# A change to a kernel

A Trainium2 kernel in raw Bass. Each change is traced through the code before it is run; then its result is given, and at the end why.

## The inputs

From the reference program:

~~~python
kernel_name = 'mk_dlrm_tower_d1_rec_r8_bdb8f2'
~~~

The reference program's inputs, by name, type and shape:

~~~text
dense_ctx: float32 [1024, 16]
ids: int32 [1024, 24]
tbl_0: float32 [125000, 16]
tbl_1: float32 [1000, 16]
tbl_2: float32 [1000, 16]
tbl_3: float32 [1000, 16]
tbl_4: float32 [1250, 16]
tbl_5: float32 [12500, 16]
tbl_6: float32 [1250, 16]
tbl_7: float32 [12500, 16]
tbl_8: float32 [125000, 16]
tbl_9: float32 [1250, 16]
tbl_10: float32 [1000, 16]
tbl_11: float32 [12500, 16]
tbl_12: float32 [12500, 16]
tbl_13: float32 [1000, 16]
tbl_14: float32 [12500, 16]
tbl_15: float32 [1250, 16]
tbl_16: float32 [1000, 16]
tbl_17: float32 [1250, 16]
tbl_18: float32 [125000, 16]
tbl_19: float32 [12500, 16]
tbl_20: float32 [125000, 16]
tbl_21: float32 [1250, 16]
tbl_22: float32 [12500, 16]
tbl_23: float32 [1000, 16]
W_top1: float32 [208, 512]
b_top1: float32 [512]
W_top2: float32 [512, 256]
b_top2: float32 [256]
W_top3: float32 [256, 1]
L0_rec_W0: float32 [576, 64]
L0_rec_W1: float32 [1536, 64]
L0_rec_W2: float32 [1536, 64]
~~~

## The kernel

This version passes the check below. Lines that stand in the diff are not repeated here, as marked.

~~~python
from contextlib import ExitStack
import numpy as np
import concourse.bass as bass
from concourse import mybir
F32 = mybir.dt.float32
F32R = mybir.dt.float32r
I32 = mybir.dt.int32
ALU = mybir.AluOpType
ACT = mybir.ActivationFunctionType
P = 128
BATCH, FEATURES, DIM, HIDDEN = 1024, 24, 16, 64
TILES = BATCH // P
CHUNK = 512
PAIR = 2 * CHUNK
COLUMNS = DIM * P
FB, HB = 8, 16
NI, NJ = FEATURES // FB, HIDDEN // HB
RING = 4
GROUP = P // DIM
GROUPS = P // GROUP
BATCHES = 4
# ... lines 22 to 28 stand in the diff
def dlrm_cin_tower(nc, ids, tables, w0, w0_mirror, w1, w2, top1, top1_bias, top2, top2_bias, top3,
                   dense_t, identity, select_h, same_sample, out):
    with ExitStack() as ctx:
        def sb(name, shape, dtype=F32):
            return ctx.enter_context(nc.sbuf_tensor(name, shape, dtype))
        def ps(name, shape):
            return ctx.enter_context(nc.psum_tensor(name, shape, F32))
        def sem(name):
            return ctx.enter_context(nc.semaphore(name))
        x0_rows = nc.dram_tensor("x0_rows", [TILES, (FEATURES + FB) * DIM, P], F32, kind="Internal").ap()
        x0_groups = nc.dram_tensor("x0_groups", [TILES, P, DIM, FEATURES], F32, kind="Internal").ap()
        x0_f = x0_rows.rearrange("s (f d) b -> s f (d b)", d=DIM)
        ids_all = sb("ids_all", [P, TILES, FEATURES], I32)
        ids_tile = sb("ids_tile", [P, FEATURES], I32)
        embedded = sb("embedded", [P, FEATURES * DIM])
        x0_t = sb("x0_t", [P, NI, P])
        x0_by_f = sb("x0_by_f", [P, 2, NI, PAIR])
        x0_by_g = sb("x0_by_g", [P, 2, NI, PAIR])
        x1_split = sb("x1_split", [P, 2, PAIR], F32R)
        products = sb("products", [P, RING, NI, PAIR])
        embedded_df = sb("embedded_df", [P, DIM, FEATURES])
        x2 = sb("x2", [HIDDEN, P, DIM])
# ... lines 51 to 62 stand in the diff
        top1_z1_dense = sb("top1_z1_dense", [HIDDEN + N_DENSE, TOP1])
        top1_z23 = sb("top1_z23", [P, TOP1])
        top2_sb = sb("top2_sb", [P, M1, TOP2])
        top3_sb = sb("top3_sb", [P, M2])
        bias1 = sb("bias1", [P, M1])
        bias2 = sb("bias2", [P, M2])
# ... lines 69 to 83 stand in the diff
        gathered = [sem(f"gathered_{i}") for i in range(NI)]
        x0_transposed = sem("x0_transposed")
        x0_t_copied = sem("x0_t_copied")
        x0_permuted = sem("x0_permuted")
        x0_stored = sem("x0_stored")
        by_f_loaded = [sem("by_f_loaded_0"), sem("by_f_loaded_1")]
        by_g_loaded = [sem("by_g_loaded_0"), sem("by_g_loaded_1")]
        x0_grouped = sem("x0_grouped")
        w0_ready = sem("w0_ready")
        select_ready = sem("select_ready")
        squares_made = sem("squares_made")
        x1_made = sem("x1_made")
        x1_high = sem("x1_high")
        x1_low = sem("x1_low")
        x1_spread = sem("x1_spread")
        products_made = sem("products_made")
        products_used = sem("products_used")
        x2_copied = sem("x2_copied")
        block_ready = sem("block_ready")
# ... lines 103 to 133 stand in the diff
        def _(sp):
            sp.dma_start(ids_all[:], ids.rearrange("s p f -> p s f")).then_inc(ids_loaded, 16)
            for dst, src in (
                (ident[:], identity), (w0_sb[:], w0), (w0_mirror_sb, w0_mirror),
                (select_f32, select_h), (w1_sb[:], w1), (sample_mask[:], same_sample),
                (w2_sb[:], w2), (top1_z1_dense[0:HIDDEN, :], top1[0:HIDDEN, :]),
                (top1_z23[:], top1[HIDDEN:3 * HIDDEN, :]),
                (top1_z1_dense[HIDDEN:, :], top1[3 * HIDDEN:, :]),
                (top2_sb[:], top2.rearrange("(k p) n -> p k n", p=P)), (top3_sb[:], top3),
                (bias1[:], top1_bias), (bias2[:], top2_bias), (z1_dense[HIDDEN:, :], dense_t),
            ):
                sp.dma_start(dst, src).then_inc(loaded, 16)
            def load_by_f(s, c, i):
                sp.dma_start(x0_by_f[:, c, i, :],
                             x0_f[s, FB * i:FB * i + FB, c * PAIR:(c + 1) * PAIR].unsqueeze(0)
                             .broadcast_to([HB, FB, PAIR])).then_inc(by_f_loaded[c], 16)
            def load_by_g(s, c, i):
                sp.dma_start(x0_by_g[:, c, i, :],
                             x0_f[s, FB * i:FB * i + HB, c * PAIR:(c + 1) * PAIR].unsqueeze(1)
                             .broadcast_to([HB, FB, PAIR])).then_inc(by_g_loaded[c], 16)
            for i in range(NI):
                sp.wait_ge(x0_t_copied, i + 1)
                sp.dma_start(x0_rows[0, i * P:(i + 1) * P, :], x0_t[:, i, :]).then_inc(x0_stored, 16)
                if i == 0:
                    sp.dma_start(x0_rows[0, FEATURES * DIM:, :], x0_t[:, 0, :]).then_inc(x0_stored, 16)
                sp.wait_ge(x0_stored, 32 + 16 * i)
                load_by_f(0, 0, i)
                if i >= 1:
                    load_by_g(0, 0, i - 1)
            load_by_g(0, 0, NI - 1)
            for i in range(NI):
                load_by_f(0, 1, i)
                load_by_g(0, 1, i)
            sp.wait_ge(x0_permuted, 1)
            sp.dma_start(x0_groups[0], embedded_df[:]).then_inc(x0_stored, 16)
            with sp.Fori(1, TILES) as s:
                sp.wait_ge(x0_t_copied, s + NI)
                sp.dma_start(x0_rows[s, 0:FEATURES * DIM, :].rearrange("(i p) b -> p i b", p=P),
                             x0_t[:]).then_inc(x0_stored, 16)
                sp.dma_start(x0_rows[s, FEATURES * DIM:, :], x0_t[:, 0, :]).then_inc(x0_stored, 16)
                sp.wait_ge(x0_permuted, s + 1)
                sp.dma_start(x0_groups[s], embedded_df[:]).then_inc(x0_stored, 16)
                sp.wait_ge(x0_stored, 48 * s + 80)
                for c in range(2):
                    sp.wait_ge(x1_made, 2 * s - 1 + c)
                    for i in range(NI):
                        load_by_g(s, c, i)
                    sp.wait_ge(products_made, 8 * s - 4 + 4 * c)
                    for i in range(NI):
                        load_by_f(s, c, i)
        @block.gpsimd
        def _(pool):
            def copy_ids(s):
                nc.gpsimd.tensor_copy(ids_tile[:], ids_all[:, s, :]).then_inc(ids_ready, 1)
                pool.wait_ge(ids_ready, s + 1)
                pool.sem_inc(pool_passed, 1)
            def gather(features):
                for f in features:
                    nc.gpsimd.indirect_dma_start(
                        out=embedded[:, f * DIM:(f + 1) * DIM], out_offset=None, in_=tables[f],
                        in_offset=bass.IndirectOffsetOnAxis(ap=ids_tile[:, f:f + 1], axis=0),
                    ).then_inc(gathered[f // FB], 16)
            def sum_d(s, c):
                part = x1_split[:, c, :].bitcast(F32)
# ... lines 198 to 204 stand in the diff
                                        ALU.add).then_inc(z1_step, 1)
                pool.wait_ge(z1_step, done + 1)
                nc.gpsimd.tensor_tensor(z1_a[:, 0:2 * P], z1_a[:, 0:2 * P], z1_a[:, 2 * P:4 * P],
                                        ALU.add).then_inc(z1_step, 1)
                pool.wait_ge(z1_step, done + 2)
                if c == 0:
                    nc.gpsimd.tensor_tensor(total, z1_a[:, 0:P], z1_a[:, P:2 * P],
                                            ALU.add).then_inc(z1_step, 1)
                else:
                    nc.gpsimd.tensor_tensor(z1_a[:, 0:P], z1_a[:, 0:P], z1_a[:, P:2 * P],
# ... lines 215 to 220 stand in the diff
            gather(range(FEATURES))
            pool.wait_ge(x0_transposed, NI)
            pool.wait_ge(x0_permuted, 1)
            copy_ids(1)
            gather(range(FEATURES))
            sum_d(0, 0)
            with pool.Fori(1, TILES - 1) as s:
                pool.wait_ge(x0_transposed, s + NI)
                pool.wait_ge(x0_permuted, s + 1)
                copy_ids(s + 1)
                gather(range(half))
                sum_d(s - 1, 1)
                gather(range(half, FEATURES))
                sum_d(s, 0)
            sum_d(TILES - 2, 1)
            sum_d(TILES - 1, 0)
            sum_d(TILES - 1, 1)
        @block.tensor
        def _(pe):
            def transpose_x0(s):
                for i in range(NI):
                    pe.wait_ge(gathered[i], 16 * FB * s + 16 * FB)
                    mm = nc.tensor.transpose(x1_ps[:, i * P:(i + 1) * P], embedded[:, i * P:(i + 1) * P], ident[:])
                mm.then_inc(x0_transposed, 1)
            def layer1(s, c):
                pe.wait_ge(squares_made, 2 * s + c + 1)
                for i in range(NI):
                    for u in range(2):
                        mm = nc.tensor.matmul(x1_ps[u * HIDDEN:(u + 1) * HIDDEN, :], w0_sb[:, i, :],
                                              x0_by_g[:, c, i, u * CHUNK:(u + 1) * CHUNK],
                                              start=(i == 0), stop=(i == NI - 1))
                mm.then_inc(x1_made, 1)
            def spread_x1(s, c, j):
                n = 8 * s + 4 * c + j
                if not (isinstance(s, int) and n < 2):
                    pe.wait_ge(products_made, n - 1)
                if j == 0:
                    pe.wait_ge(x1_high, 4 * s + 2 * c + 2)
                    pe.wait_ge(x1_low, 4 * s + 2 * c + 2)
                for u in range(2):
                    cols = slice(u * CHUNK, (u + 1) * CHUNK)
                    mm = nc.tensor.matmul(x1_by_h[:, j % 2, cols], select[:, j, :], x1_split[:, c, cols],
                                          start=True, stop=True)
                mm.then_inc(x1_spread, 1)
            def layer2(s, c, j):
                pe.wait_ge(products_made, 8 * s + 4 * c + j + 1)
                if j == 0 and not (isinstance(s, int) and 2 * s + c == 0):
                    pe.wait_ge(x2_copied, 4 * s + 2 * c)
                for i in range(NI):
                    for u in range(2):
                        mm = nc.tensor.matmul(x2_ps[u * HIDDEN:(u + 1) * HIDDEN, :], w1_sb[:, j, i, :],
                                              products[:, j % RING, i, u * CHUNK:(u + 1) * CHUNK],
                                              start=(j == 0 and i == 0), stop=(j == NJ - 1 and i == NI - 1))
                mm.then_inc(products_used, 1)
            def transpose_groups(bank, s, k):
                if k == 0:
                    pe.wait_ge(x2_copied, 4 * s + 4)
                pe.sem_inc(pe_passed, 1)
                columns = x2[:].rearrange("r (g b) d -> r g (b d)", b=GROUP)
                for n in range(PER_BATCH):
                    mm = nc.tensor.transpose(bank[:, n * HIDDEN:(n + 1) * HIDDEN],
                                             columns[:, k * PER_BATCH + n, :], ident[0:HIDDEN, 0:HIDDEN])
                return mm
            def interact_groups(bank, s, k):
                pe.wait_ge(block_ready, 8 * s + 9)
                for n in range(PER_BATCH):
                    g = k * PER_BATCH + n
                    nc.tensor.matmul(bank[0:HIDDEN, n * BLOCK:(n + 1) * BLOCK],
                                     grouped_x2[:, g, :], block_x0[:, g, 0:1 + HALF_F, :],
                                     start=True, stop=True)
                    mm = nc.tensor.matmul(bank[HIDDEN:P, n * BLOCK + GROUP:(n + 1) * BLOCK],
# ... lines 292 to 342 stand in the diff
                layer2(s, 0, 0)
                spread_x1(s, 0, 3)
                if not last:
                    pe.wait_ge(x0_t_copied, s + 1 + NI)
                layer1(s, 1)
                steps(s, 0)
                layer2(s, 0, 1)
# ... lines 350 to 375 stand in the diff
                nc.tensor.transpose(bank[:, 0:P], embedded[:, i * P:(i + 1) * P], ident[:]
                                    ).then_inc(x0_transposed, 1)
            pe.wait_ge(w0_ready, 1)
            pe.wait_ge(select_ready, 1)
            pe.wait_ge(x0_t_copied, NI)
            layer1(0, 0)
# ... lines 382 to 393 stand in the diff
                dve.wait_ge(by_f_loaded[c], 48 * s + 48)
                dve.wait_ge(by_g_loaded[c], 48 * s + 48)
                nc.vector.tensor_tensor(x0_by_g[:, c], x0_by_f[:, c], x0_by_g[:, c],
                                        ALU.mult).then_inc(squares_made, 1)
            def product(s, c, j):
                n = 8 * s + 4 * c + j
                dve.wait_ge(x1_spread, n + 1)
                if not (isinstance(s, int) and n < RING):
                    dve.wait_ge(products_used, n + 1 - RING)
                spread = x1_by_h[:, j % 2, :].unsqueeze(1).broadcast_to([P, NI, PAIR])
                nc.vector.tensor_tensor(products[:, j % RING], x0_by_f[:, c], spread,
                                        ALU.mult).then_inc(products_made, 1)
            def low_part(s, c):
                dve.wait_ge(x1_high, 4 * s + 2 * c + 2)
                for u in range(2):
                    here, there = slice(u * HIDDEN, (u + 1) * HIDDEN), slice((1 - u) * HIDDEN, (2 - u) * HIDDEN)
# ... lines 410 to 457 stand in the diff
                for i in range(NI):
                    act.wait_ge(gathered[i], 16 * FB * s + 16 * FB)
                act.wait_ge(x0_stored, 48 * s + 32)
                nc.scalar.activation(embedded_df[:], embedded[:].rearrange("p (f d) -> p d f", d=DIM),
                                     ACT.Copy).then_inc(x0_permuted, 1)
                act.wait_ge(x0_transposed, s + NI)
                nc.scalar.activation(x0_t[:], x1_ps[:, 0:NI * P].rearrange("p (i b) -> p i b", i=NI),
                                     ACT.Copy).then_inc(x0_t_copied, 1)
# ... lines 466 to 472 stand in the diff
                    nc.scalar.activation(x1_split[rows, c, cols], x1_ps[rows, :],
                                         ACT.Copy).then_inc(x1_high, 1)
# ... lines 475 to 481 stand in the diff
                                         x2_ps[u * HIDDEN:(u + 1) * HIDDEN, :].rearrange("r (d b) -> r d b", d=dims),
                                         ACT.Copy).then_inc(x2_copied, 1)
            def block_diagonal(s):
                act.wait_ge(x0_grouped, 16 * s + 16)
                for b in range(GROUP):
                    nc.scalar.activation(block_x0[:, :, 1:, b], grouped_x0[:], ACT.Copy,
                                         scale=sample_mask[:, b:b + 1]).then_inc(block_ready, 1)
            def load_groups(s, first=False):
                act.wait_ge(x0_stored, 48 * s + 80)
                if not first:
                    act.wait_ge(block_ready, 8 * s + 1)
                act.dma_start(grouped_x0[:], x0_groups[s].rearrange("(g b) d f -> (b d) g f", b=GROUP)
                              ).then_inc(x0_grouped, 16)
            def copy_groups(bank, s, k):
                return nc.scalar.activation(grouped_x2[:, k * PER_BATCH:(k + 1) * PER_BATCH, :],
                                            bank[:, 0:PER_BATCH * HIDDEN].rearrange(
# ... lines 498 to 565 stand in the diff
                                 ACT.Copy).then_inc(block_ready, 1)
            for i, bank in enumerate((x1_ps, x2_ps, group_ps[:, 0, :])):
                act.wait_ge(x0_transposed, i + 1)
                nc.scalar.activation(x0_t[:, i, :], bank[:, 0:P], ACT.Copy).then_inc(x0_t_copied, 1)
# ... lines 570 to 583 stand in the diff
    for j in range(NJ):
        for h in range(HB):
            select_h[:, HB * j + h, j, h, :] = 1.0
    same_sample = np.repeat(np.eye(GROUP, dtype=np.float32), DIM, axis=0)
    return identity, select_h.reshape(P, NJ, P), same_sample
def kernel(**inputs):
    import concourse.bacc as bacc
    from concourse.bass_utils import run_bass_kernel_spmd
    x = {k: np.asarray(v) for k, v in inputs.items()}
    identity, select_h, same_sample = constants()
    w0 = x["L0_rec_W0"].reshape(FEATURES, FEATURES, HIDDEN)
    w0_rows = np.stack([np.roll(w0, -FB * i, axis=1)[FB * i:FB * i + FB, 0:HB] for i in range(NI)])
    w0_back = np.stack([np.roll(w0, -FB * i, axis=0)[0:HB, FB * i:FB * i + FB] for i in range(NI)])
    w0_back[:, 0:FB] = 0.0
    arrays = {
        "ids": x["ids"].reshape(TILES, P, FEATURES),
        "w0": w0_rows.transpose(2, 1, 0, 3).reshape(P, NI, HIDDEN),
        "w0_mirror": w0_back.transpose(1, 2, 0, 3).reshape(P, NI, HIDDEN),
        "w1": x["L0_rec_W1"].reshape(NI, FB, NJ, HB, HIDDEN).transpose(3, 1, 2, 0, 4).reshape(P, NJ, NI, HIDDEN),
        "w2": x["L0_rec_W2"].reshape(2, HALF_F, HIDDEN, HIDDEN).transpose(0, 2, 1, 3).reshape(P, HALF_F, HIDDEN),
        "top1": x["W_top1"], "top1_bias": x["b_top1"].reshape(M1, P).T,
        "top2": x["W_top2"], "top2_bias": x["b_top2"].reshape(M2, P).T,
        "top3": x["W_top3"].reshape(M2, P).T, "dense_t": x["dense_ctx"].T,
        "identity": identity, "select_h": select_h, "same_sample": same_sample,
    }
    names = [f"tbl_{f}" for f in range(FEATURES)]
    arrays.update({n: x[n] for n in names})
    arrays = {f"in_{k}": np.ascontiguousarray(v) for k, v in arrays.items()}
    nc = bacc.Bacc("TRN2", target_bir_lowering=False, num_devices=1)
    aps = {k[3:]: nc.dram_tensor(k, v.shape, mybir.dt.from_np(v.dtype), kind="ExternalInput").ap()
           for k, v in arrays.items()}
    out = nc.dram_tensor("out_y", (BATCH, 1), F32, kind="ExternalOutput").ap()
    dlrm_cin_tower(nc, aps["ids"], [aps[n] for n in names], aps["w0"], aps["w0_mirror"], aps["w1"],
                   aps["w2"], aps["top1"], aps["top1_bias"], aps["top2"], aps["top2_bias"], aps["top3"],
                   aps["dense_t"], aps["identity"], aps["select_h"], aps["same_sample"], out)
    result = run_bass_kernel_spmd(nc, [arrays], core_ids=[0])
    return result.results[0]["out_y"]
~~~

## The check

Each version is built for the chip and then run in the instruction-level simulator with its race detector on. The run must end, and the outputs must be finite and agree with the reference within bounds. A version can fail by a data race, a semaphore race, a deadlock, NaN or inf, wrong values, a read of memory that it has not written, or a refusal by the build. The simulator fills memory that was never written with NaN and refuses most reads of bytes that still belong to an earlier tile.

## Change 1, to the kernel above

~~~diff
--- before.py
+++ after.py
@@ -22,7 +22,6 @@
 PER_BATCH = GROUPS // BATCHES
 HALF_F = FEATURES // 2
 BLOCK = (HALF_F + 1) * GROUP
-HALF = TILES // 2
 TOP1, TOP2 = 512, 256
 N_DENSE = 16
 M1, M2 = TOP1 // P, TOP2 // P
@@ -51,12 +50,13 @@
         grouped_x2 = sb("grouped_x2", [P, GROUPS, HIDDEN])
         grouped_x0 = sb("grouped_x0", [P, GROUPS, FEATURES])
         block_x0 = sb("block_x0", [P, GROUPS, 1 + FEATURES, GROUP])
-        inter = sb("inter", [P, HALF_F, CHUNK])
+        inter = sb("inter", [P, HALF_F, P])
         z23 = sb("z23", [P, BATCH])
         z1_a = sb("z1_a", [P, CHUNK])
         z1 = sb("z1", [P, BATCH])
         z1_dense = sb("z1_dense", [HIDDEN + N_DENSE, BATCH])
-        upper = sb("upper", [HIDDEN, CHUNK])
+        z1_upper = sb("z1_upper", [HIDDEN, P])
+        z3_upper = sb("z3_upper", [HIDDEN, P])
         w0_sb = sb("w0_sb", [P, NI, HIDDEN])
         w1_sb = sb("w1_sb", [P, NJ, NI, HIDDEN])
         w2_sb = sb("w2_sb", [P, HALF_F, HIDDEN])
@@ -69,15 +69,15 @@
         ident = sb("ident", [P, P])
         select = sb("select", [P, NJ, P], F32R)
         sample_mask = sb("sample_mask", [P, GROUP])
-        hidden1 = sb("hidden1", [P, M1, CHUNK])
-        hidden2 = sb("hidden2", [P, M2, CHUNK])
+        hidden1 = sb("hidden1", [P, M1, P])
+        hidden2 = sb("hidden2", [P, M2, P])
+        y_row = sb("y_row", [1, BATCH])
         x1_by_h = ps("x1_by_h", [P, 2, PAIR])
         x1_ps = ps("x1_ps", [P, CHUNK])
         x2_ps = ps("x2_ps", [P, CHUNK])
         group_ps = ps("group_ps", [P, 2, CHUNK])
-        select_f32 = hidden1[:, 0, :].rearrange("p (j q) -> p j q", j=NJ)
-        w0_mirror_sb = hidden2[:, 0, 0:NI * HIDDEN].rearrange("p (i o) -> p i o", i=NI)
-        y_row = hidden1[0:1, 0, :]
+        select_f32 = hidden1[:]
+        w0_mirror_sb = hidden2[:].rearrange("p m b -> p (m b)")[:, 0:NI * HIDDEN].rearrange("p (i o) -> p i o", i=NI)
         ids_loaded = sem("ids_loaded")
         loaded = sem("loaded")
         ids_ready = sem("ids_ready")
@@ -103,31 +103,21 @@
         z1_step = sem("z1_step")
         step_made = sem("step_made")
         step_copied = sem("step_copied")
-        z1_moved, z1_added = sem("z1_moved"), sem("z1_added")
         z3_moved, z3_added = sem("z3_moved"), sem("z3_added")
         stored = sem("stored")
         pe_passed, pool_passed = sem("pe_passed"), sem("pool_passed")
-        USUAL = (("T0", "T1"), ("T2", "T3"), ("I0",), ("I1",), ("I2",), ("I3",))
-        PLANS = {5: (("T0", "T1"), ("T2", "T3", "Z"), ("I0",), ("I1", "A0"), ("A1", "I2"), ("A2", "I3")),
-                 6: (("T0", "T1", "A3"), ("T2", "T3"), ("B0", "I0"), ("I1",), ("B1", "I2"), ("I3", "Y")),
-                 7: (("T0", "T1"), ("T2", "T3"), ("I0",), ("I1", "I2"), ("I3",), ()),
-                 8: (("T0", "T1", "T2", "T3", "I0", "I1", "I2", "I3",
-                      "Z", "A0", "A1", "A2", "A3", "B0", "B1", "Y"),)}
-        STEP = {}
-        for t in sorted(PLANS):
-            for name in (name for place in PLANS[t] for name in place):
-                STEP[t, name] = 2 * BATCHES * (min(PLANS) - 1) + len(STEP)
-        def step_number(t, name):
-            if (isinstance(t, int) and t in PLANS):
-                return STEP[t, name]
-            return 2 * BATCHES * (t - 1) + int(name[1]) + (BATCHES if name[0] == "I" else 0)
-        def step_bank(t, name):
-            number = step_number(t, name) if isinstance(t, int) else int(name[1])
-            return group_ps[:, number % 2, :]
-        def steps_at(t, place):
-            if isinstance(t, int) and t in PLANS:
-                return PLANS[t][place]
-            return () if isinstance(t, int) and t == 0 else USUAL[place]
+        PLACES = (("T0", "T1"), ("T2", "T3"), ("I0", "I1"), ("I2", "I3"), ("Z",),
+                  ("A0", "A1", "A2", "A3"), ("B0", "B1"), ("Y",))
+        STEPS = tuple(name for place in PLACES for name in place)
+        OFFSET = {name: n for n, name in enumerate(STEPS)}
+        def step_number(s, name):
+            return len(STEPS) * s + OFFSET[name]
+        end_banks = [group_ps[:, 0, :], group_ps[:, 1, :]] + [
+            x1_by_h[:, j, u * CHUNK:(u + 1) * CHUNK] for j in range(2) for u in range(2)]
+        def step_bank(s, name):
+            if isinstance(s, int) and s == TILES - 1:
+                return end_banks[OFFSET[name] % len(end_banks)]
+            return group_ps[:, OFFSET[name] % 2, :]
         LOADED = 16 * 15
         block = ctx.enter_context(nc.Block())
         @block.sync
@@ -198,7 +188,7 @@
                 total = z1[:, bass.ts(s, P)]
                 pool.wait_ge(x1_high, 4 * s + 2 * c + 2)
                 pool.wait_ge(x1_low, 4 * s + 2 * c + 2)
-                done = 7 * s + 3 * c
+                done = 9 * s + 3 * c
                 if not (isinstance(s, int) and s + c == 0):
                     pool.wait_ge(z1_step, done)
                 nc.gpsimd.tensor_tensor(z1_a[:], part[:, 0:CHUNK], part[:, CHUNK:PAIR],
@@ -215,6 +205,11 @@
                                             ALU.add).then_inc(z1_step, 1)
                     pool.wait_ge(z1_step, done + 3)
                     nc.gpsimd.tensor_tensor(total, total, z1_a[:, 0:P], ALU.add).then_inc(z1_step, 1)
+                    pool.wait_ge(z1_step, done + 4)
+                    nc.gpsimd.tensor_copy(z1_upper[:], z1[HIDDEN:P, bass.ts(s, P)]).then_inc(z1_step, 1)
+                    pool.wait_ge(z1_step, done + 5)
+                    nc.gpsimd.tensor_tensor(z1_dense[0:HIDDEN, bass.ts(s, P)], z1[0:HIDDEN, bass.ts(s, P)],
+                                            z1_upper[:], ALU.add).then_inc(z1_step, 1)
             half = FEATURES // 2
             pool.wait_ge(ids_loaded, 16)
             copy_ids(0)
@@ -292,51 +287,61 @@
                                           grouped_x2[:, g, :], block_x0[:, g, 1 + HALF_F:, :],
                                           start=True, stop=True)
                 return mm
-            def sum_z3(bank, u):
-                pe.wait_ge(step_copied, STEP[5 if u == 0 else 8, "Z"] + (1 if u == 0 else 2))
-                for t in range(HALF_F):
-                    half = t % 2
-                    mm = nc.tensor.matmul(bank[half * HIDDEN:(half + 1) * HIDDEN, :], w2_sb[:, t, :],
-                                          inter[:, t, :], start=(t < 2), stop=(t >= HALF_F - 2))
+            def sum_z3(bank):
+                for k in range(HALF_F):
+                    half = k % 2
+                    mm = nc.tensor.matmul(bank[half * HIDDEN:(half + 1) * HIDDEN, 0:P], w2_sb[:, k, :],
+                                          inter[:, k, :], start=(k < 2), stop=(k >= HALF_F - 2))
                 return mm
-            def mlp1(bank, u, m):
-                cols, units = slice(u * CHUNK, (u + 1) * CHUNK), slice(m * P, (m + 1) * P)
-                pe.wait_ge(z1_added, u + 1)
-                nc.tensor.matmul(bank, top1_z1_dense[:, units], z1_dense[:, cols], start=True, stop=False)
-                pe.wait_ge(z3_added, u + 1)
-                return nc.tensor.matmul(bank, top1_z23[:, units], z23[:, cols], start=False, stop=True)
-            def mlp2(bank, t, m):
-                pe.wait_ge(step_copied, STEP[t, "A3"] + 3)
+            def mlp1(bank, s, m):
+                cols, units = bass.ts(s, P), slice(m * P, (m + 1) * P)
+                if m == 0:
+                    pe.wait_ge(z1_step, 9 * s + 9)
+                    pe.wait_ge(z3_added, s + 1)
+                nc.tensor.matmul(bank[:, 0:P], top1_z1_dense[:, units], z1_dense[:, cols],
+                                 start=True, stop=False)
+                return nc.tensor.matmul(bank[:, 0:P], top1_z23[:, units], z23[:, cols],
+                                        start=False, stop=True)
+            def mlp2(bank, m):
                 for k in range(M1):
-                    mm = nc.tensor.matmul(bank, top2_sb[:, k, m * P:(m + 1) * P], hidden1[:, k, :],
+                    mm = nc.tensor.matmul(bank[:, 0:P], top2_sb[:, k, m * P:(m + 1) * P], hidden1[:, k, :],
                                           start=(k == 0), stop=(k == M1 - 1))
                 return mm
-            def mlp3(bank, t):
-                pe.wait_ge(step_copied, STEP[t, "B1"] + 3)
+            def mlp3(bank):
                 for k in range(M2):
-                    mm = nc.tensor.matmul(bank[0:1, :], top3_sb[:, k:k + 1], hidden2[:, k, :],
+                    mm = nc.tensor.matmul(bank[0:1, 0:P], top3_sb[:, k:k + 1], hidden2[:, k, :],
                                           start=(k == 0), stop=(k == M2 - 1))
                 return mm
-            def steps(t, place):
-                for name in steps_at(t, place):
-                    number, bank = step_number(t, name), step_bank(t, name)
-                    pe.wait_ge(step_copied, number + 1)
-                    if isinstance(t, int) and (t, "Z") in STEP and number == STEP[t, "Z"] + 2:
-                        pe.wait_ge(z3_added, 1 if t == 5 else 2)
-                    u, m = (1 if isinstance(t, int) and t == 8 else 0), int(name[1:] or 0)
-                    if name[0] == "T":
-                        mm = transpose_groups(bank, t - 1, m)
-                    elif name[0] == "I":
-                        mm = interact_groups(bank, t - 1, m)
-                    elif name == "Z":
-                        mm = sum_z3(bank, u)
-                    elif name[0] == "A":
-                        mm = mlp1(bank, u, m)
-                    elif name[0] == "B":
-                        mm = mlp2(bank, 8 if t == 8 else 6, m)
-                    else:
-                        mm = mlp3(bank, t)
-                    mm.then_inc(step_made, 1)
+            def step(s, name):
+                number, bank, m = step_number(s, name), step_bank(s, name), int(name[1:] or 0)
+                if isinstance(s, int) and s == TILES - 1:
+                    needed = {"I": f"T{m}", "Z": "I3", "B": "A3", "Y": "B1"}.get(name[0])
+                    copied = [step_number(s, needed) + 3] if needed else []
+                    if OFFSET[name] < 2:
+                        copied.append(number + 1)
+                    elif OFFSET[name] >= len(end_banks):
+                        copied.append(number - len(end_banks) + 3)
+                    if copied:
+                        pe.wait_ge(step_copied, max(copied))
+                else:
+                    pe.wait_ge(step_copied, number + (2 if name in ("Z", "B0", "Y") else 1))
+                if name[0] == "T":
+                    mm = transpose_groups(bank, s, m)
+                elif name[0] == "I":
+                    mm = interact_groups(bank, s, m)
+                elif name == "Z":
+                    mm = sum_z3(bank)
+                elif name[0] == "A":
+                    mm = mlp1(bank, s, m)
+                elif name[0] == "B":
+                    mm = mlp2(bank, m)
+                else:
+                    mm = mlp3(bank)
+                mm.then_inc(step_made, 1)
+            def steps(s, place):
+                if not (isinstance(s, int) and s == 0):
+                    for name in PLACES[place]:
+                        step(s - 1, name)
             def tile(s, last=False):
                 if not last:
                     transpose_x0(s + 1)
@@ -350,26 +355,30 @@
                 steps(s, 1)
                 spread_x1(s, 1, 0)
                 layer2(s, 0, 2)
+                steps(s, 2)
                 spread_x1(s, 1, 1)
                 layer2(s, 0, 3)
+                steps(s, 3)
                 spread_x1(s, 1, 2)
-                steps(s, 2)
                 layer2(s, 1, 0)
+                steps(s, 4)
                 spread_x1(s, 1, 3)
                 if not last:
                     layer1(s + 1, 0)
-                steps(s, 3)
                 layer2(s, 1, 1)
-                steps(s, 4)
+                steps(s, 5)
                 if not last:
                     spread_x1(s + 1, 0, 0)
                 layer2(s, 1, 2)
+                steps(s, 6)
                 if not last:
                     spread_x1(s + 1, 0, 1)
+                else:
+                    steps(s, 7)
                 layer2(s, 1, 3)
                 if not last:
                     spread_x1(s + 1, 0, 2)
-                steps(s, 5)
+                    steps(s, 7)
             pe.wait_ge(loaded, LOADED)
             for i, bank in enumerate((x1_ps, x2_ps, group_ps[:, 0, :])):
                 pe.wait_ge(gathered[i], 16 * FB)
@@ -382,12 +391,11 @@
             for j in range(NJ - 1):
                 spread_x1(0, 0, j)
             tile(0)
-            with pe.Fori(1, HALF + 1) as s:
+            with pe.Fori(1, TILES - 1) as s:
                 tile(s)
-            tile(5)
-            tile(6)
-            tile(7, last=True)
-            steps(8, 0)
+            tile(TILES - 1, last=True)
+            for name in STEPS:
+                step(TILES - 1, name)
         @block.vector
         def _(dve):
             def square(s, c):
@@ -410,48 +418,34 @@
                     cols = slice(u * CHUNK, (u + 1) * CHUNK)
                     nc.vector.tensor_tensor(x1_split[there, c, cols], x1_ps[here, :], x1_split[here, c, cols],
                                             ALU.subtract).then_inc(x1_low, 1)
-            def add_z1(u):
-                cols = slice(u * CHUNK, (u + 1) * CHUNK)
-                dve.wait_ge(z1_moved, u + 1)
-                nc.vector.tensor_tensor(z1_dense[0:HIDDEN, cols], z1[0:HIDDEN, cols], upper[:],
-                                        ALU.add).then_inc(z1_added, 1)
-            def add_z3(u):
-                bank = step_bank(8 if u else 5, "Z")
-                dve.wait_ge(z3_moved, u + 1)
-                nc.vector.tensor_tensor(z23[HIDDEN:P, u * CHUNK:(u + 1) * CHUNK], bank[0:HIDDEN, :], upper[:],
-                                        ALU.add).then_inc(z3_added, 1)
-            def pair(s, c, nxt, mlp=False):
-                product(s, c, 0)
-                if mlp:
-                    add_z1(0)
-                product(s, c, 1)
-                if nxt is not None:
-                    square(*nxt)
-                product(s, c, 2)
-                if nxt is not None:
-                    low_part(*nxt)
-                product(s, c, 3)
-                if mlp:
-                    add_z3(0)
+            def add_z3(s):
+                dve.wait_ge(z3_moved, s + 1)
+                nc.vector.tensor_tensor(z23[HIDDEN:P, bass.ts(s, P)], step_bank(s, "Z")[0:HIDDEN, 0:P],
+                                        z3_upper[:], ALU.add).then_inc(z3_added, 1)
+            def tile(s, last=False):
+                for c in range(2):
+                    nxt = (s, 1) if c == 0 else None if last else (s + 1, 0)
+                    product(s, c, 0)
+                    product(s, c, 1)
+                    if c == 1 and not (isinstance(s, int) and s == 0):
+                        add_z3(s - 1)
+                    if nxt:
+                        square(*nxt)
+                    product(s, c, 2)
+                    if nxt:
+                        low_part(*nxt)
+                    product(s, c, 3)
             dve.wait_ge(loaded, LOADED)
             nc.vector.tensor_tensor(w0_sb[HIDDEN:P], w0_sb[HIDDEN:P], w0_mirror_sb[HIDDEN:P],
                                     ALU.add).then_inc(w0_ready, 1)
             nc.vector.tensor_copy(select[:], select_f32).then_inc(select_ready, 1)
             square(0, 0)
             low_part(0, 0)
-            pair(0, 0, (0, 1))
-            pair(0, 1, (1, 0))
-            with dve.Fori(1, HALF + 1) as s:
-                pair(s, 0, (s, 1))
-                pair(s, 1, (s + 1, 0))
-            pair(5, 0, (5, 1), mlp=True)
-            pair(5, 1, (6, 0))
-            pair(6, 0, (6, 1))
-            pair(6, 1, (7, 0))
-            pair(7, 0, (7, 1))
-            pair(7, 1, None)
-            add_z1(1)
-            add_z3(1)
+            tile(0)
+            with dve.Fori(1, TILES - 1) as s:
+                tile(s)
+            tile(TILES - 1, last=True)
+            add_z3(TILES - 1)
         @block.scalar
         def _(act):
             def copy_x0(s):
@@ -466,7 +460,7 @@
             def high_part(s, c):
                 act.wait_ge(x1_made, 2 * s + c + 1)
                 if not (isinstance(s, int) and s == 0):
-                    act.wait_ge(z1_step, 7 * s - 4 + 4 * c)
+                    act.wait_ge(z1_step, 9 * s - 8 + 3 * c)
                     act.wait_ge(x1_spread, 8 * s - 4 + 4 * c)
                 for u in range(2):
                     rows, cols = slice(u * HIDDEN, (u + 1) * HIDDEN), slice(u * CHUNK, (u + 1) * CHUNK)
@@ -475,7 +469,7 @@
             def copy_x2(s, c):
                 act.wait_ge(products_used, 8 * s + 4 * c + 4)
                 if c == 0 and not (isinstance(s, int) and s == 0):
-                    act.wait_ge(step_made, step_number(s, "T3") + 1)
+                    act.wait_ge(step_made, step_number(s - 1, "T3") + 1)
                 for u in range(2):
                     d0, dims = 8 * c + 4 * u, CHUNK // P
                     nc.scalar.activation(x2[:, :, d0:d0 + dims].rearrange("r b d -> r d b"),
@@ -498,68 +492,63 @@
                                                 "p (n r) -> p n r", n=PER_BATCH), ACT.Copy)
             def copy_interactions(bank, s, k):
                 first = k * PER_BATCH * GROUP
-                in_half = s % HALF if isinstance(s, int) else s
                 block = bank[:, 0:PER_BATCH * BLOCK].rearrange("p (n t b) -> p t n b", n=PER_BATCH, b=GROUP)
                 nc.scalar.activation(
                     z23[0:HIDDEN, bass.ds(s * P + first, PER_BATCH * GROUP)].rearrange(
                         "p (n b) -> p n b", n=PER_BATCH), block[0:HIDDEN, 0], ACT.Copy)
                 return nc.scalar.activation(
-                    inter[:, :, bass.ds(in_half * P + first, PER_BATCH * GROUP)].rearrange(
-                        "p t (n b) -> p t n b", n=PER_BATCH), block[:, 1:], ACT.Copy)
-            def move_z1(u):
-                act.wait_ge(z1_step, 7 * HALF * (u + 1))
-                nc.scalar.activation(upper[:], z1[HIDDEN:P, u * CHUNK:(u + 1) * CHUNK],
-                                     ACT.Copy).then_inc(z1_moved, 1)
-            def move_z3(bank, u):
-                act.wait_ge(z1_added, u + 1)
-                act_moved = nc.scalar.activation(upper[:], bank[HIDDEN:P, :], ACT.Copy)
-                act_moved.then_inc(z3_moved, 1)
-                act.wait_ge(z3_moved, u + 1)
-                return act.sem_inc(step_copied, 1)
+                    inter[:, :, first:first + PER_BATCH * GROUP].rearrange("p t (n b) -> p t n b", n=PER_BATCH),
+                    block[:, 1:], ACT.Copy)
+            def move_z3(bank, s):
+                if not (isinstance(s, int) and s == 0):
+                    act.wait_ge(z3_added, s)
+                nc.scalar.activation(z3_upper[:], bank[HIDDEN:P, 0:P], ACT.Copy).then_inc(z3_moved, 1)
+                act.wait_ge(z3_moved, s + 1)
+                act.sem_inc(step_copied, 1)
             def relu(to, bank, bias, m):
-                return nc.scalar.activation(to[:, m, :], bank, ACT.Relu, bias=bias[:, m:m + 1])
-            def copies(t, place):
-                for name in steps_at(t, place):
-                    number, bank = step_number(t, name), step_bank(t, name)
-                    act.wait_ge(step_made, number + 1)
-                    u, m = (1 if isinstance(t, int) and t == 8 else 0), int(name[1:] or 0)
-                    if name[0] == "T":
-                        copy_groups(bank, t - 1, m).then_inc(step_copied, 1)
-                    elif name[0] == "I":
-                        copy_interactions(bank, t - 1, m).then_inc(step_copied, 1)
-                    elif name == "Z":
-                        move_z3(bank, u)
-                    elif name[0] == "A":
-                        relu(hidden1, bank, bias1, m).then_inc(step_copied, 1)
-                    elif name[0] == "B":
-                        relu(hidden2, bank, bias2, m).then_inc(step_copied, 1)
-                    else:
-                        nc.scalar.activation(y_row, bank[0:1, :], ACT.Copy).then_inc(step_copied, 1)
-                        act.wait_ge(step_copied, number + 3)
-                        act.dma_start(out.rearrange("b o -> o b")[:, u * CHUNK:(u + 1) * CHUNK], y_row
-                                      ).then_inc(stored, 16)
-            def tile(s, first=False, last=False):
+                return nc.scalar.activation(to[:, m, :], bank[:, 0:P], ACT.Relu, bias=bias[:, m:m + 1])
+            def copy_step(s, name):
+                bank, m = step_bank(s, name), int(name[1:] or 0)
+                act.wait_ge(step_made, step_number(s, name) + 1)
+                if name[0] == "T":
+                    copy_groups(bank, s, m).then_inc(step_copied, 1)
+                elif name[0] == "I":
+                    copy_interactions(bank, s, m).then_inc(step_copied, 1)
+                elif name == "Z":
+                    move_z3(bank, s)
+                elif name[0] == "A":
+                    relu(hidden1, bank, bias1, m).then_inc(step_copied, 1)
+                elif name[0] == "B":
+                    relu(hidden2, bank, bias2, m).then_inc(step_copied, 1)
+                else:
+                    nc.scalar.activation(y_row[:, bass.ts(s, P)], bank[0:1, 0:P],
+                                         ACT.Copy).then_inc(step_copied, 1)
+            def copies(s, place):
+                if not (isinstance(s, int) and s == 0):
+                    for name in PLACES[place]:
+                        copy_step(s - 1, name)
+            def tile(s, last=False):
+                first = isinstance(s, int) and s == 0
+                load_groups(s, first)
                 if not last:
                     copy_x0(s + 1)
-                if isinstance(s, int) and s == 5:
-                    move_z1(0)
                 high_part(s, 1)
                 copies(s, 0)
                 copies(s, 1)
-                if not first:
-                    block_diagonal(s - 1)
+                copies(s, 2)
+                copies(s, 3)
                 copy_x2(s, 0)
-                copies(s, 2)
-                load_groups(s, first)
+                copies(s, 4)
                 if not last:
                     high_part(s + 1, 0)
-                copies(s, 3)
-                copies(s, 4)
+                block_diagonal(s)
+                copies(s, 5)
+                copies(s, 6)
                 if last:
-                    block_diagonal(s)
-                    move_z1(1)
+                    copies(s, 7)
                 copy_x2(s, 1)
-                copies(s, 5)
+                if not last:
+                    copies(s, 7)
             act.wait_ge(loaded, LOADED)
             act.sem_inc(step_copied, 2)
             nc.scalar.activation(block_x0[:, :, 0, :], sample_mask[:].unsqueeze(1).broadcast_to([P, GROUPS, GROUP]),
@@ -570,14 +559,15 @@
             nc.scalar.activation(embedded_df[:], embedded[:].rearrange("p (f d) -> p d f", d=DIM),
                                  ACT.Copy).then_inc(x0_permuted, 1)
             high_part(0, 0)
-            tile(0, first=True)
-            with act.Fori(1, HALF + 1) as s:
+            tile(0)
+            with act.Fori(1, TILES - 1) as s:
                 tile(s)
-            tile(5)
-            tile(6)
-            tile(7, last=True)
-            copies(8, 0)
-            act.wait_ge(stored, 32)
+            tile(TILES - 1, last=True)
+            for name in STEPS:
+                copy_step(TILES - 1, name)
+            act.wait_ge(step_copied, step_number(TILES - 1, "Y") + 3)
+            act.dma_start(out.rearrange("b o -> o b"), y_row[:]).then_inc(stored, 16)
+            act.wait_ge(stored, 16)
 def constants():
     identity = np.eye(P, dtype=np.float32)
     select_h = np.zeros((2, HIDDEN, NJ, HB, FB), np.float32)
~~~

### Trace

1. The hunks in order.
- `HALF` goes. `inter`, `hidden1`, `hidden2` shrink to 128 columns. `upper` splits into `z1_upper` and `z3_upper`. `y_row` becomes its own `[1, BATCH]` buffer. `select_f32` and `w0_mirror_sb` alias the smaller buffers.
- `z1_moved`/`z1_added` go. The plan table becomes `PLACES`: 16 steps per tile, on two `group_ps` banks, six banks for tile 7.
- `sum_d` gains a copy and an add on gpsimd; its stride becomes 9.
- PE: `sum_z3`, `mlp1`, `mlp2`, `mlp3`, `step`, `steps`, new places in `tile`, a final loop over `STEPS`.
- DVE: `add_z3(s)` per tile; `add_z1` goes.
- Act: the `high_part` wait, the `copy_x2` wait, `move_z3`, `copy_step`, `load_groups` first, `block_diagonal(s)` in its own tile, one output DMA.

2. Aliases and space. `hidden1[:]` is [128, 4, 128], the shape of `select_h`. `hidden2` flattened gives 256 floats; 192 are used, as `w0_mirror` needs. Both are read by DVE before `w0_ready`/`select_ready`, which PE awaits before tile 0; the first relu comes in tile 1. SBUF use falls: `inter` alone drops from 24 KiB to 6 KiB per partition.

3. `z1_step` count. c=0 makes 3 increments. c=1 makes add, add, add, add, copy, add = 6. The sum is 9, so `done = 9*s + 3*c` holds; each op first waits for the previous count, also across tiles (9s+9 is the next `done`). `high_part(s, c)` overwrites `x1_split[:, c]`, which within `sum_d(s-1, c)` only the first add reads. That add ends at 9(s-1)+3c+1 = 9s-8+3c, exactly the new wait. For s=1, c=0 this is 1; for s=7, c=1 it is 58. PE's reads are covered by the kept `x1_spread` wait.

4. Is `tensor_copy(z1_upper[:], z1[HIDDEN:P, ...])` on gpsimd legal and ordered? It is SBUF to SBUF, from partitions 64-127 to 0-63. The Trainium skill's GPSIMD page says that a Pool instruction reading what another core wrote needs a semaphore wait. `pool.wait_ge(z1_step, done + 4)` precedes the copy and `done + 5` the add, so both are ordered. That page also says a core works on its own 16 partitions; its warning nevertheless assumes reads of another core's partitions, so a refusal is possible but not shown. The add has both inputs at partition 0.

5. Step counter. Act starts `step_copied` at 2, so step n waiting for n+1 means steps to n-2 are copied: the previous user of bank n%2. Tile 0: T0 is 0, I0 is 4, Z 8, A0 9, B0 13, Y 15.
- I0 waits 5 (through T2), enough for T0; I1 waits 6 (through T3).
- Z, B0 and Y wait n+2: I3, A3 and B1 copied. B1 follows B0, so A3 holds there.
- A0 (bank 1) waits 10: I3 copied. A1 (bank 0) follows A0's `z3_added` wait, so DVE's read of the Z bank has ended.
- T0 of the next tile (16, bank 0) waits 17, through B1; T1 waits 18, through Y.

6. Is the sequencer's `sem_inc(step_copied, 1)` in `move_z3` ordered with activation increments? Z was made only after I3's copy was counted, and `z3_moved` is awaited before the increment. A0's copy is issued later. Ordered.

7. Tile 7's six banks. Offsets 0 and 1 wait for number+1 (113, 114). Offsets 2-5 use `x1_by_h`; DVE's last read ended with `products_made` 64, awaited by `layer2(7, 1, 3)`. I2 (offset 6) waits for T2+3, which covers T0's bank. Z is offset 8, bank 2, after I3; `add_z3(7)` picks 8%6=2 too. B1 (offset 14) returns to bank 2 after A0's `z3_added >= 8`. Y (offset 15) waits for B1, later than A0 in bank 3. For tile 6 run from `tile(7)`, s is 6, so all engines choose `group_ps`.

8. Single buffers. `inter` is rewritten at I0 of the next tile, after Act passed `step_made` for Z. `hidden1` is rewritten at A0, after B1; `hidden2` after Y. `z3_upper` waits `z3_added >= s`. `grouped_x2` is rewritten at T0 after I3 was made. `x2` is rewritten by `copy_x2(s, 0)` after T3 of s-1. `block_diagonal(s)` follows `copies(s, 3)`, so I3 has read `block_x0`. `load_groups(s)` waits `block_ready` 8s+1, the end of `block_diagonal(s-1)`, and `x0_stored` 48s+80, the store of `x0_groups[s]`.

9. Deadlock at s=3. Act: `load_groups` needs 224 on `x0_stored`; SP's increments follow `copy_x0(3)`, run in tile 2. `high_part(3, 1)` needs `layer1(3, 1)`. Copies 0-3 match PE places 0-3, all before PE's `layer2(3, 1, 0)`, which needs `x2_copied` 14 from `copy_x2(3, 0)`, itself after `layer2(3, 0, 3)`. I0 needs `block_ready` 25, given in Act's tile 2.
PE then issues Z; Act moves it; DVE's `add_z3(2)` follows `product(3, 1, 1)`, whose spread and ring slot were issued earlier. Only then comes `square(4, 0)`, and PE asks for it in `layer1(4, 0)`, after place 4. The order closes.
A0 needs `z1_step` 27 from `sum_d(2, 1)`, between the gathers of pool trip 3; PE passed those gathers in `transpose_x0(4)`. A2 needs A0 copied, which sits behind `high_part(4, 0)` (made from `layer1(4, 0)`, `z1_step` 28 from `sum_d(3, 0)`) and `block_diagonal(3)`. None waits on A2.
Y follows `spread_x1(4, 0, 2)`, which needs `product(4, 0, 0)`; that waits for `x1_spread` 33 and `products_used` 29.

10. Ends. Trip 0 has no steps because of `s == 0`; trip 1 waits `z3_added >= 0`. In `tile(7)` PE runs place 7 before `layer2(7, 1, 3)`, and Act runs `copies(7, 7)` before `copy_x2(7, 1)`; B1 and Y need neither. `z1_step` 72 comes from the unconditional `sum_d(7, 1)`. The total of `step_copied` is 2+128=130, equal to 127+3 before the DMA. `y_row` has 1024 values and `stored` reaches 16.

11. Values and operands. `add_z3` has one PSUM input, as the Trainium skill's PSUM page requires. `sum_z3` starts one group on each partition half, in different quadrants, so neither clears the other's bits. `mlp1` reads 80 rows of `z1_dense`: 64 from gpsimd, 16 from the awaited DMA. New register offsets appear in PE, DVE and Act operands; gpsimd and Act already used such offsets, and the remaining chance of refusal lies there and in step 4.

12. No fault appears in the printed lines. The riskiest new access is A1 overwriting the Z bank while DVE may read it; `pe.wait_ge(z3_added, s + 1)` at m == 0 closes it. The forecast is a pass, with some doubt about builder rules.

Verdict before the run: it passes the check (chance of passing: 80 in 100).

### Result

The version failed with a data race.

~~~text
RaceCondition: Serialization hazard (Pool instruction with Q7 core 4 reading SBUF partitions 64-79 then Pool instruction with Q7 core 0 reading SBUF partitions 64-79): the earlier instruction completes at semaphore $103 >= 384 and engine Pool has only waited for $103 >= 256 when the current instruction issues; two Q7 cores both reading, or both writing, the same 16 SBUF partitions at the same time can corrupt data and hang the Pool engine (seen on trn2 hardware). Make the Pool engine wait for the earlier instruction's completion before it issues the current one.
Earlier instruction:
I-376 :  PL DMACopy out=[dt.float32@embedded_set+112:[[384, 128], [1, 16]]] in=[dt.float32@in_tbl_7_set:[[16, 12500], [1, 16]], dt.int32@ids_tile_set+7:[[24, 128], [1, 1]], R[Pool_last_index_374]] queue=qPoolDynamic mode=Copy oob_is_err=True cce_op=AluOpType.bypass single_packet=False ant_dge_precooked=False  update:S[gathered_0]+=16
Current instruction:
I-424 :  PL TensorCopy out=[dt.float32@z1_upper_set:[[128, 64], [1, 128]]] in=[dt.float32@z1_set:R[Pool_tmp_429][[1024, 64], [1, 128]]]  update:S[z1_step]++1
~~~

## Trying a fix

The message pairs I-376, the gather of feature 7, whose Q7 core 4 reads partitions 64-79 of `ids_tile`, with I-424, the added `tensor_copy` to `z1_upper`. Its input starts at partition 64, so core 0 reads partitions 64-79. In pool trip 1, `gather(range(half))` issues features 0-11 of tile 2, bringing `gathered_0` to 3 * 128 = 384; `sum_d(0, 1)` then waits only on `x1_high`, `x1_low` and `z1_step`. Pool knows 256. The copy must wait for all issued gathers: in `sum_d(s, 1)`, 128*s + 256 plus 128, 64 and 0 for the three semaphores. The calls for tiles 6 and 7 follow every gather, so there the count is 1024. Waiting just before the copy keeps the sums and their order; other Pool operands start at partition 0 or their cores agree.

~~~diff
--- before.py
+++ after.py
@@ -206,4 +206,10 @@
                     pool.wait_ge(z1_step, done + 3)
                     nc.gpsimd.tensor_tensor(total, total, z1_a[:, 0:P], ALU.add).then_inc(z1_step, 1)
+                    for i in range(NI):
+                        if isinstance(s, int) and s >= TILES - 2:
+                            pool.wait_ge(gathered[i], 16 * FB * TILES)
+                        else:
+                            issued = min(max(FEATURES // 2 - FB * i, 0), FB)
+                            pool.wait_ge(gathered[i], 16 * FB * s + 32 * FB + 16 * issued)
                     pool.wait_ge(z1_step, done + 4)
                     nc.gpsimd.tensor_copy(z1_upper[:], z1[HIDDEN:P, bass.ts(s, P)]).then_inc(z1_step, 1)
~~~

Each wait counts exactly the gathers already issued: 384, 320 and 256 in trip 1, 1024 at the end. Later increments come from Pool after the wait, so they are safe, and a gather's completion depends on nothing behind it, so no deadlock follows. The copy is itself awaited through `done + 5` before the add and later gathers. A wrong count would hang trip 1 or tile 6. A second fault in the reordered step schedule could still have been hidden. Chance of passing: 84 in 100.

The patched version passed the check.

The run confirms that waiting on the gathers before the copy closes the reported hazard; the patched version was not run on a chip. It cures the fault and gives up overlap: Pool's copy, add and later gathers wait for gathers in flight. In the loop the `gathered[2]` wait adds nothing, because Pool's `x0_transposed` wait already covers that count. The waits for tiles 6 and 7 add nothing either: `sum_d(6, 1)` first waits for `x1_high` 28, and Act makes that only after `copy_x0(7)` has waited for 1024 on all three semaphores. "A wrong count would hang" holds only for one too high; in the loop, one too low on `gathered[1]` can leave the hazard open.

## Why change 1 failed

The rule comes from the message: two Q7 cores must not both read, or both write, the same 16 partitions at once. A Pool compute operand's cores are counted from its start partition. The Trainium skill's GPSIMD page adds that consecutive Pool instructions are no barrier between cores. Before the change the move was Act's `move_z1`, and no printed Pool compute operand started off partition 0. By the message the hazard can corrupt data and hang the Pool engine on trn2, though this kernel was not run there.

The trace in hindsight. Step 4 went wrong. It named the right instruction and its partitions 64-127, then concluded "so both are ordered". Only the data dependence on `z1` and `z1_upper` was tested. It fixed core ownership by absolute partition and noted the shifted read only as a possible refusal.

The printed code showed the neighbours: `gather(range(half))` stands directly before `sum_d(s - 1, 1)`, and nothing in the failing `sum_d` waits on `gathered`. Step 9 even placed `sum_d(2, 1)` "between the gathers of pool trip 3" without asking which cores those gathers use.

Step 12 said "No fault appears in the printed lines", which was false, and ranked A1 over the Z bank as riskiest. That access was closed, and the Pool copy was the one left open. The deciding counts in steps 3 and 5 hold, and the patched version keeps them.

To carry over. When work moves to GPSIMD with an operand that starts off partition 0, recount which Q7 core touches which 16 partitions, and check that every earlier Pool instruction still in flight whose cores would clash there, indirect gathers included, has been awaited, even if the two share no bytes. The moved instruction must in turn be awaited before a later Pool instruction whose cores would clash with its own.
